# A change to a kernel

A Trainium2 kernel in raw Bass. Each change is traced through the code before it is run; then its result is given, and at the end why.

## The inputs

From the reference program:

~~~python
kernel_name = 'mk_hybrid_d1_jaxref_r8_0cd0e3'
~~~

The reference program's inputs, by name, type and shape:

~~~text
L0_attn_a_x: float32 [4, 512, 128]
L0_attn_a_proj_w: float32 [2, 128, 512]
L0_attn_a_proj_b: float32 [2, 512]
L0_attn_a_reto_w: float32 [2, 128, 128]
L0_attn_a_reto_b: float32 [2, 128]
L0_attn_a_ln1_g: float32 [2, 128]
L0_attn_a_ln1_b: float32 [2, 128]
L0_attn_a_ln2_g: float32 [2, 128]
L0_attn_a_ln2_b: float32 [2, 128]
L0_attn_a_ffn1_w: float32 [2, 128, 512]
L0_attn_a_ffn1_b: float32 [2, 512]
L0_attn_a_ffn2_w: float32 [2, 512, 128]
L0_attn_a_ffn2_b: float32 [2, 128]
L0_attn_a_lnf_g: float32 [128]
L0_attn_a_lnf_b: float32 [128]
L0_attn_b_Wq: float32 [16, 128, 8]
L0_attn_b_Wk: float32 [16, 128, 8]
L0_attn_b_Wv: float32 [16, 128, 8]
L0_attn_b_Wo: float32 [128, 128]
L0_attn_b_bo: float32 [128]
L0_ffn_gate_w: float32 [128, 8]
L0_ffn_w1: float32 [8, 128, 512]
L0_ffn_w3: float32 [8, 128, 512]
L0_ffn_w2: float32 [8, 512, 128]
~~~

## The kernel

This version passes the check below. Parts that the changes do not touch are left out, as marked.

~~~python
from contextlib import ExitStack
import numpy as np
import concourse.bass as bass
from concourse import mybir
ALU = mybir.AluOpType
ACT = mybir.ActivationFunctionType
F32 = mybir.dt.float32
F32R = mybir.dt.float32r
BF16 = mybir.dt.bfloat16
I32 = mybir.dt.int32
AX_X = mybir.AxisListType.X
P = 128
D = 128
NT = 16
SEQ = 4
TPS = NT // SEQ
L = TPS * P
LAYERS = 2
# ... lines 19 to 39 left out
C_ONES = C_G128 + 1
# ... lines 41 to 60 left out
LN0, LNF, LNM1, LNC, LNM2 = 0, 2 * LAYERS + 1, 2 * LAYERS + 2, 2 * LAYERS + 3, 2 * LAYERS + 4
TURNED = [n for n in range(9) if n not in (LN0, LNF)]
# ... lines 63 to 83 left out
    for layer in range(LAYERS):
# ... lines 85 to 124 left out
def mixer_kernel(nc, a_x, a_const, a_decay, a_proj_w, a_proj_bc, a_kv_b, a_reto_w, a_reto_b, a_lng, a_lnb,
                 a_lnf, a_ffn1_w, a_ffn1_b, a_ffn2_w, a_ffn2_b, a_wqkv, a_wo, a_bo,
                 a_gate_w, a_w1, a_w3, a_w2, a_out):
    with ExitStack() as ctx:
# ... lines 129 to 132 left out
        def sem(name):
            return ctx.enter_context(nc.semaphore(name))
# ... lines 135 to 143 left out
        lnf = sb("lnf", [P, 2, D])
# ... lines 145 to 148 left out
        ffn2_b = sb("ffn2_b", [1, LAYERS, D])
# ... lines 150 to 158 left out
        X = sb("X", [P, NT, D])
        R = sb("R", [P, NT, D])
        xn = sb("xn", [P, NT, D])
# ... lines 162 to 181 left out
        qkt_att = R[:, 0:2 * TPS, :].rearrange("p (a i) n -> p a (i n)", a=2)
# ... lines 183 to 218 left out
        PB = ps("PB", [P, 2, 512])
        PC = ps("PC", [P, 2, 512])
# ... lines 221 to 224 left out
        ones_row = const[0:1, C_ONES:C_ONES + P]
# ... lines 226 to 229 left out
        in_ffn = sem("in_ffn")
# ... lines 231 to 233 left out
        out_done = sem("out_done")
        filled = sem("filled")
        stack_fill = sem("stack_fill")
        parts_out = sem("parts_out")
        st_in = (sem("st_ina"), sem("st_inb"))
        max_out = sem("max_out")
        max_in = sem("max_in")
        v_chain = sem("v_chain")
        p_chain = sem("p_chain")
        xn_ready = sem("xn_ready")
        stats_sb = sem("stats_sb")
        nrm_sb = sem("nrm_sb")
        xn_act = sem("xn_act")
        ring_ps = sem("ring_ps")
        ring_sb = sem("ring_sb")
        pair_ps = sem("pair_ps")
        pair_sb = (sem("pair_sba"), sem("pair_sbb"))
        xl_ready = sem("xl_ready")
        qt_sb = sem("qt_sb")
        q2_sb = sem("q2_sb")
        q3_sb = sem("q3_sb")
        qg_sb = sem("qg_sb")
        kv_ps = sem("kv_ps")
        kv_sb = sem("kv_sb")
        vp_sb = sem("vp_sb")
        kg_sb = sem("kg_sb")
        sc_ps = sem("sc_ps")
        pm_sb = sem("pm_sb")
        re_ps = sem("re_ps")
        rg_sb = sem("rg_sb")
        state_sb = sem("state_sb")
        ro_ps = sem("ro_ps")
        ro_up = sem("ro_up")
        f1_ps = sem("f1_ps")
# ... lines 268 to 273 stand in the diff
        lg_e = sem("lg_e")
        w_hi = sem("w_hi")
        w_lo = sem("w_lo")
        m1a_ps = sem("m1a_ps")
        m1_ps = sem("m1_ps")
        m1_si = sem("m1_si")
        m1_sb = sem("m1_sb")
        m2_ps = sem("m2_ps")
        m2_up = sem("m2_up")
        att_const = sem("att_const")
        va_sb = sem("va_sb")
        mx_sb = sem("mx_sb")
        ex_ps = sem("ex_ps")
        ex_sb = sem("ex_sb")
        av_ps = sem("av_ps")
        ao_raw = sem("ao_raw")
        in_ret_n, in_ffn_n, in_att_n = 5 * 16, 10 * 16, 2 * 16
        block = ctx.enter_context(nc.Block())
        A = LAYERS * SEQ
        def wait_ring(eng, *key):
            eng.wait_ge(ring_sb, RING[key] + 1)
        def wait_pair(eng, *key):
            eng.wait_ge(pair_sb[PAIR[key] % 2], PAIR[key] // 2 + 1)
        def wait_front(eng, what, c):
            if c >= A + 2:
                wait_pair(eng, what, c - A)
            else:
                wait_ring(eng, *front_key(what, c))
        @block.sync
        def _(sp):
            x_t = a_x.rearrange("(t p) d -> p t d", p=P)
            for s in range(SEQ):
                sp.dma_start(X[:, TPS * s:TPS * s + TPS, :], x_t[:, TPS * s:TPS * s + TPS, :]).then_inc(in_x[s], 16)
                if s == 0:
# ... lines 308 to 314 left out
            for b in range(2):
                for stack, fill in ((qst, zeros), (kst, ones)):
                    sp.dma_start(stack[KQ:KS, b, :].rearrange("r (h n) -> r h n", h=H),
                                 fill.unsqueeze(1).to_broadcast([KS - KQ, H, L])).then_inc(stack_fill, 16)
            sp.dma_start(decay[:, :, :], a_decay.rearrange("p (h n) -> p h n", h=H)).then_inc(in_decay, 16)
            sp.dma_start(reto_w[:, :, :], a_reto_w.rearrange("l d n -> d l n")).then_inc(in_ffn, 16)
            sp.dma_start(reto_b[:, :, :], a_reto_b.rearrange("(a l) n -> a l n", a=1)).then_inc(in_ffn, 16)
            sp.dma_start(lnf[:, :, :], a_lnf.partition_broadcast(P)).then_inc(in_ffn, 16)
            sp.dma_start(ffn1_w, a_ffn1_w.rearrange("l d n -> d l n")).then_inc(in_ffn, 16)
            sp.dma_start(ffn1_b[:, :, :], a_ffn1_b.rearrange("p (l f) -> p l f", l=LAYERS)).then_inc(in_ffn, 16)
            for layer in range(LAYERS):
                sp.dma_start(ffn2_w[:, layer, :, :],
                             a_ffn2_w[layer].rearrange("(f p) n -> p f n", p=P)).then_inc(in_ffn, 16)
            sp.dma_start(ffn2_b[:, :, :], a_ffn2_b.rearrange("(a l) n -> a l n", a=1)).then_inc(in_ffn, 16)
            sp.dma_start(gate_w[:, :], a_gate_w).then_inc(in_ffn, 16)
            sp.dma_start(bo[:, :], a_bo.rearrange("(a n) -> a n", a=1)).then_inc(in_ffn, 16)
            def stacks(c):
# ... lines 332 to 340 left out
                if 2 <= c < LAYERS * SEQ + 2:
                    sp.wait_ge(sc_ps, 2 * TPS * (c - 1))
                if c >= LAYERS * SEQ + 2:
                    sp.wait_ge(ex_ps, NV * (c - 1 - LAYERS * SEQ))
                for u in range(NP3):
                    r = slice(NP3 * HD * u, NP3 * HD * (u + 1))
                    q = parts_dram[b, 0:NP3, 0].rearrange("i (k h) n -> i k (h n)", h=H)
                    k = parts_dram[b, u:u + NP3, 1].rearrange("i (k h) n -> i k (h n)", h=H)
                    sp.dma_start(qst[r, b, :], q).then_inc(st_in[b], 16)
                    sp.dma_start(kst[r, b, :], k).then_inc(st_in[b], 16)
                sp.dma_start(qst[KQ:KQ + NP3, b, :], qst[KQ + 8:KQ + 8 + NP3, b, :]).then_inc(st_in[b], 16)
            def expert_w13(m, e):
                n = m * E + e
                if n >= 2:
                    sp.wait_ge(w_lo, n - 1)
                    sp.wait_ge(w_hi, n - 1)
                sp.dma_start(w13[n % 2][:, 0, :], a_w1[e]).then_inc(in_w13[n % 2], 16)
                sp.dma_start(w13[n % 2][:, 1, :], a_w3[e]).then_inc(in_w13[n % 2], 16)
            def expert_w2(m, e):
                n = m * E + e
                if n >= 2:
                    sp.wait_ge(m2_ps, SEQ * (n - 1))
                sp.dma_start(w2[n % 2], a_w2[e].rearrange("(f p) d -> p f d", p=P)).then_inc(in_w2[n % 2], 16)
            def maxima(g):
                b = (g // NG) % 2
                o = (g % NG) * HG * L
                wait_pair(sp, "mx", g)
                if g >= 1:
                    sp.wait_ge(max_in, 16 * g)
                sp.dma_start(max_dram, mxT).then_inc(max_out, 16)
                sp.wait_ge(max_out, 16 * (g + 1))
                sp.dma_start(qst[KQ:KQ + NP3, b, o:o + HG * L], max_dram.rearrange("(i h) n -> i (h n)", h=HG)
                             ).then_inc(max_in, 16)
# ... lines 374 to 384 stand in the diff
            sp.dma_start(wqkv, a_wqkv.rearrange("c d n -> d c n")).then_inc(in_att, 16)
            sp.dma_start(wo, a_wo).then_inc(in_att, 16)
            for e in range(2, E):
                expert_w13(0, e)
                expert_w2(0, e)
            expert_w13(1, 0)
            expert_w13(1, 1)
            stacks(A)
            stacks(A + 1)
            expert_w2(1, 0)
            expert_w2(1, 1)
            for g in range(NG * SEQ):
                maxima(g)
                if g % NG == 0 and 1 <= g // NG < SEQ - 1:
                    stacks(A + g // NG + 1)
            for e in range(2, E):
                expert_w13(1, e)
                expert_w2(1, e)
            o_t = a_out.rearrange("(t p) d -> p t d", p=P)
            for s in range(SEQ):
                sp.wait_ge(m2_up, 2 * SEQ * E - SEQ + s + 1)
                sp.dma_start(o_t[:, TPS * s:TPS * s + TPS, :], X[:, TPS * s:TPS * s + TPS, :]).then_inc(out_done, 16)
            sp.wait_ge(out_done, 16 * SEQ)
        @block.gpsimd
        def _(pool):
            nc.gpsimd.memset(pm[0:KS - KQ, 0:2, 0:L // 2], 0.0).then_inc(filled, 1)
            pool.wait_ge(filled, 1)
            nc.gpsimd.memset(ones[0:NP3, :], 1.0).then_inc(filled, 1)
            pool.wait_ge(filled, 2)
            nc.gpsimd.memset(vp, 0.0)
            def first_rest(c):
                wait_front(pool, "k", c)
                nc.gpsimd.tensor_tensor(qkt_ret if c < A else qkt_att, qkf[:, :, :], qkp[:, 0, :, :],
                                        ALU.subtract).then_inc(qt_sb, 1)
            def second_rest(c):
                pool.wait_ge(q2_sb, c + 1)
                nc.gpsimd.tensor_tensor(qkp[:, 2, :, :], qkt_ret if c < A else qkt_att, qkp[:, 1, :, :],
                                        ALU.subtract).then_inc(q3_sb, 1)
            def part_rests(c):
                first_rest(c)
                second_rest(c)
            def link(ins):
                p_chain_n[0] += 1
                ins.then_inc(p_chain, 1)
                pool.wait_ge(p_chain, p_chain_n[0])
            p_chain_n = [0]
            def norm_factors(b):
                pool.wait_ge(stats_sb, b + 1)
                if b >= 1:
                    pool.wait_ge(xn_act, b)
                v, y, z, w = (nrm[:, k, :] for k in range(4))
                link(nc.gpsimd.tensor_scalar(v, mvr[:, b % 2, :, 1], EPS, None, ALU.add))
                link(nc.gpsimd.tensor_scalar(y.bitcast(I32), v.bitcast(I32), -0.5, float(0x5f3759df),
                                             ALU.mult, ALU.add))
                for _ in range(3):
                    link(nc.gpsimd.tensor_tensor(z, y, y, ALU.mult))
                    link(nc.gpsimd.tensor_tensor(z, z, v, ALU.mult))
                    link(nc.gpsimd.tensor_scalar(z, z, -0.5, 1.5, ALU.mult, ALU.add))
                    link(nc.gpsimd.tensor_tensor(y, y, z, ALU.mult))
                link(nc.gpsimd.tensor_tensor(w, y, mvr[:, b % 2, :, 0], ALU.mult))
                nc.gpsimd.tensor_scalar(w, w, -1.0, None, ALU.mult).then_inc(nrm_sb, 1)
            def decay_k(g):
                pool.wait_ge(kv_sb, g + 1)
                if g >= 2:
                    pool.wait_ge(re_ps, g - 1)
                nc.gpsimd.tensor_copy(
                    vp[:, g % 2, :, :].rearrange("p a (g r) -> p a g r", g=HG)[:, :, :, 0:HD],
# ... lines 452 to 457 stand in the diff
                wait_ring(pool, "turn", (LNM1, LNM2)[m], s)
                nc.gpsimd.tensor_tensor(xl[:, s * L:(s + 1) * L], xT[:, t % 2, :],
                                        xh[:, s * L:(s + 1) * L].bitcast(F32), ALU.subtract).then_inc(xl_ready, 1)
            def low_weights(n):
                pool.wait_ge(in_w13[n % 2], 32 * (n // 2 + 1))
                pool.wait_ge(w_hi, n + 1)
                if n >= 2:
                    pool.wait_ge(m1_ps, SEQ * FB * (n - 1))
                nc.gpsimd.tensor_tensor(w13l[:, n % 2, :, :], w13[n % 2],
                                        w13h[:, n % 2, :, :].bitcast(F32), ALU.subtract).then_inc(w_lo, 1)
            pool.wait_ge(in_const, 16)
            part_rests(0)
            for layer in range(LAYERS):
                for s in range(SEQ):
                    if s + 1 < SEQ:
                        first_rest(layer * SEQ + s + 1)
                    decay_k(layer * NT + s * TPS)
                    if s + 1 < SEQ:
                        second_rest(layer * SEQ + s + 1)
                    decay_k(layer * NT + s * TPS + 1)
                    if s >= 1:
                        norm_factors(layer * SEQ + s - 1)
                    for k in range(2, TPS):
                        decay_k(layer * NT + s * TPS + k)
# ... lines 482 to 487 stand in the diff
            nc.gpsimd.memset(va[:, :, :, :], 0.0).then_inc(va_zero, 1)
            pool.wait_ge(va_zero, 1)
            for j in range(TPS):
# ... lines 491 to 498 stand in the diff
                if m == 0:
                    part_rests(A)
                    part_rests(A + 1)
                    for s in range(2, SEQ):
                        part_rests(A + s)
        @block.vector
        def _(dve):
            chain = [0]
            def link(ins):
                chain[0] += 1
                ins.then_inc(v_chain, 1)
                dve.wait_ge(v_chain, chain[0])
            def bc(ap, shape, axis):
                return ap.unsqueeze(axis).to_broadcast(shape)
            def norm(n, s, src, out, count=1):
                tiles = count * TPS
                for k in range(tiles):
                    ins = nc.vector.bn_stats(st6[:, k, :], src[:, TPS * s + k, :])
                link(ins)
                for k in range(tiles):
                    ins = nc.vector.bn_aggr(mv[:, k, :], st6[:, k, :])
                link(ins)
                v, y, z = (rs[:, i, 0:tiles] for i in range(3))
                link(nc.vector.tensor_scalar(v, mv[:, 0:tiles, 1], EPS, None, ALU.add))
                link(nc.vector.tensor_scalar(y.bitcast(I32), v.bitcast(I32), -0.5, float(0x5f3759df),
                                             ALU.mult, ALU.add))
                for _ in range(3):
                    link(nc.vector.tensor_tensor(z, y, y, ALU.mult))
                    link(nc.vector.scalar_tensor_tensor(out=z, in0=z, scalar=-0.5, in1=v, op0=ALU.mult,
                                                        op1=ALU.mult))
                    link(nc.vector.scalar_tensor_tensor(out=y, in0=z, scalar=1.5, in1=y, op0=ALU.add,
                                                        op1=ALU.mult))
                for k in range(tiles):
                    t = TPS * s + k
                    ins = nc.vector.tensor_scalar(out[:, t, :], src[:, t, :], mv[:, k, 0:1], y[:, k:k + 1],
# ... lines 534 to 539 stand in the diff
                def keys_values(t):
                    g = layer * NT + t
                    dve.wait_ge(kv_ps, g + 1)
                    if g >= 2:
                        dve.wait_ge(re_ps, g - 1)
                        dve.wait_ge(kg_sb, g - 1)
                        dve.wait_ge(vp_sb, g - 1)
                    nc.vector.tensor_tensor(kvb[:, g % 2, :], PC[:, 0, 0:2 * D], kv_b[:, layer, :],
                                            ALU.add).then_inc(kv_sb, 1)
                def decay_q(s):
                    c = layer * SEQ + s
                    wait_front(dve, "q", c)
                    if c >= 2:
                        dve.wait_ge(re_ps, TPS * (c - 1))
                    nc.vector.tensor_tensor(
                        qgT[:, c % 2, :].rearrange("p (t n) -> p t n", t=TPS),
                        qkf[:, 0, :].rearrange("p (t n) -> p t n", t=TPS),
                        bc(const[:, C_GQ:C_GQ + P], [P, TPS, P], 1), ALU.mult).then_inc(qg_sb, 1)
                def decay_scores(t, u):
                    g = layer * NT + t
                    dve.wait_ge(sc_ps, 2 * g + u + 1)
                    src = PA if u == 0 else PB
                    nc.vector.tensor_tensor(pm[:, 2 * (g % 2) + u, :],
                                            src[:, :, :].rearrange("p b n -> p (b n)"),
                                            decay[:, 8 * u:8 * u + 8, :].rearrange("p h n -> p (h n)"),
                                            ALU.mult).then_inc(pm_sb, 1)
                def gate(t):
                    g = layer * NT + t
                    c = g // TPS
                    dve.wait_ge(re_ps, g + 1)
                    wait_ring(dve, "xo", layer, t // TPS)
                    if g >= 2:
                        dve.wait_ge(ro_ps, g - 1)
                    nc.vector.tensor_tensor(rgT[:, g % 2, :], PC[:, 1, 0:P],
                                            sxT[:, c % 2, (t % TPS) * P:(t % TPS + 1) * P],
                                            ALU.mult).then_inc(rg_sb, 1)
                    if t % TPS < TPS - 1:
                        link(nc.vector.tensor_tensor(dst[:, :], PC[:, 1, P:2 * P], const[:, C_BLK:C_BLK + P],
                                                     ALU.mult))
                        if t % TPS == 0:
                            ins = nc.vector.tensor_copy(state[:, g % 2, :], dst[:, :])
                        else:
                            ins = nc.vector.scalar_tensor_tensor(
                                out=state[:, g % 2, :], in0=state[:, (g - 1) % 2, :],
                                scalar=const[:, C_G128:C_G128 + 1], in1=dst[:, :], op0=ALU.mult, op1=ALU.add)
                        ins.then_inc(state_sb, 1)
                        dve.wait_ge(state_sb, c * (TPS - 1) + t % TPS + 1)
                def add_out(t):
                    g = layer * NT + t
                    dve.wait_ge(ro_ps, g + 1)
                    nc.vector.tensor_tensor(R[:, t, :], PC[:, 1, 0:D], R[:, t, :], ALU.add).then_inc(ro_up, 1)
                    dve.wait_ge(ro_up, g + 1)
                    ins = nc.vector.bn_stats(str_[:, t % TPS, :], R[:, t, :])
                    if t % TPS == TPS - 1:
                        link(ins)
                        c = g // TPS
                        if c >= 2:
                            dve.wait_ge(nrm_sb, c - 1)
                        for k in range(TPS):
                            ins = nc.vector.bn_aggr(mvr[:, c % 2, k, :], str_[:, k, :])
                        ins.then_inc(stats_sb, 1)
                decay_q(0)
                if layer == 0:
                    dve.wait_ge(in_x[2], 16)
                    dve.wait_ge(in_x[3], 16)
                    norm(LN0, 2, X, R, 2)
                    norm(1, 2, R, xn, 2)
                    dve.wait_ge(in_decay, 16)
                    dve.wait_ge(in_ffn, in_ffn_n)
                    dve.wait_ge(stack_fill, 4 * 16)
                for t in range(NT + 2):
                    if t < NT:
                        keys_values(t)
                        if t % TPS == 2 and t // TPS + 1 < SEQ:
                            decay_q(t // TPS + 1)
                        decay_scores(t, 0)
                    if t >= 2:
                        add_out(t - 2)
                    if t < NT:
                        decay_scores(t, 1)
# ... lines 620 to 642 stand in the diff
                wait_ring(dve, "router", m, s)
                link(nc.vector.tensor_reduce(lgm[:, :], lg[:, :, :], AX_X, ALU.max))
                nc.vector.tensor_tensor(lgd[:, :, :], lg[:, :, :], bc(lgm[:, :], [P, TPS, E], 2),
                                        ALU.subtract).then_inc(lg_d, 1)
                for k in range(TPS):
                    for o, op in ((cgt, ALU.is_gt), (cge, ALU.is_ge)):
                        ins = nc.vector.tensor_tensor(o[:, k, :, :], bc(lg[:, k, :], [P, E, E], 1),
                                                      bc(lg[:, k, :], [P, E, E], 2), op)
                link(ins)
                flat = cge.rearrange("p k a b -> p k (a b)")
                link(nc.vector.tensor_tensor(flat, flat, bc(const[:, C_TRI:C_TRI + E * E], [P, TPS, E * E], 1),
                                             ALU.mult))
                link(nc.vector.tensor_tensor(cgt, cgt, cge, ALU.max))
                nc.vector.tensor_reduce(rank[:, :, :], cgt, AX_X, ALU.add).then_inc(routed, 1)
                dve.wait_ge(routed, c + 1)
                dve.wait_ge(lg_e, c + 1)
                w = wi[:, TPS * s:TPS * s + TPS, :]
                link(nc.vector.scalar_tensor_tensor(out=w, in0=rank[:, :, :], scalar=2.0, in1=lge[:, :, :],
                                                    op0=ALU.is_lt, op1=ALU.mult))
                link(nc.vector.tensor_reduce(wsum[:, :], w, AX_X, ALU.add))
                link(nc.vector.reciprocal(wsum[:, :], wsum[:, :]))
                link(nc.vector.tensor_tensor(w, w, bc(wsum[:, :], [P, TPS, E], 2), ALU.mult))
            def round_weights(n):
                dve.wait_ge(in_w13[n % 2], 32 * (n // 2 + 1))
                if n >= 2:
                    dve.wait_ge(m1_ps, SEQ * FB * (n - 1))
                    dve.wait_ge(w_lo, n - 1)
                nc.vector.tensor_copy(w13h[:, n % 2, :, :], w13[n % 2]).then_inc(w_hi, 1)
            def experts(m):
                def add_expert(e, s):
                    b = (m * E + e) * SEQ + s
                    dve.wait_ge(m2_ps, b + 1)
                    if e >= 1:
                        dve.wait_ge(m2_up, b - SEQ + 1)
                    for k in range(TPS):
                        t = TPS * s + k
                        ins = nc.vector.scalar_tensor_tensor(
                            out=X[:, t, :], in0=PC[:, b % 2, k * D:(k + 1) * D], scalar=wi[:, t, e:e + 1],
                            in1=X[:, t, :], op0=ALU.mult, op1=ALU.add)
                    ins.then_inc(m2_up, 1)
                    if e == E - 1 and m == 0:
                        dve.wait_ge(m2_up, b + 1)
                        norm(LNC, s, X, xn)
                route(m, 0)
                prev = None
                for e in range(E):
                    for s in range(SEQ):
                        b = (m * E + e) * SEQ + s
                        for f in range(FB):
# ... lines 692 to 696 left out
                            nc.vector.tensor_tensor(hT[:, b % 2, f, :], silu_a[:, g % 2, :],
                                                    PB[:, g % 2, :], ALU.mult).then_inc(m1_sb, 1)
# ... lines 699 to 706 left out
            def attention():
# ... lines 708 to 724 left out
                def minus_max(g):
# ... lines 726 to 729 left out
                    link(nc.vector.tensor_scalar(mxb[:, :, 0, :], rmax[:, :, :], -1.0, None, ALU.mult))
                    link(nc.vector.scalar_tensor_tensor(out=mxr[:, :, :], in0=rmax[:, :, :], scalar=-1.0,
                                                        in1=mxb[:, :, 0, :], op0=ALU.mult, op1=ALU.subtract))
                    link(nc.vector.tensor_copy(mxb[:, :, 1, :], mxr[:, :, :]))
                    link(nc.vector.tensor_tensor(mxb[:, :, 2, :], mxr[:, :, :], mxb[:, :, 1, :], ALU.subtract))
# ... lines 735 to 737 left out
                def weigh(s, b):
# ... lines 739 to 741 left out
                    link(nc.vector.reciprocal(rden[:, b, :, :, :], o[:, :, :, HG * HD:HG * HD + HG]))
                    for c in range(2):
                        a = 2 * b + c
                        ins = nc.vector.tensor_tensor(
                            xn[:, TPS * s:TPS * s + TPS, HG * HD * a:HG * HD * (a + 1)].rearrange(
                                "p i (g k) -> p i g k", g=HG),
                            PA[:, n % 2, :].rearrange("p (i c g k) -> p i c g k", i=TPS, c=2, k=HD)[:, :, c, 0:HG, :],
                            bc(rden[:, b, :, c, :], [P, TPS, HG, HD], 3), ALU.mult)
                    ins.then_inc(pair_sb[n % 2], 1)
                def add_out(s):
                    n = PAIR[("wo", s)]
                    dve.wait_ge(pair_ps, n + 1)
                    r = slice(TPS * s, TPS * s + TPS)
                    nc.vector.tensor_tensor(X[:, r, :], PA[:, n % 2, :].rearrange("p (i n) -> p i n", i=TPS),
                                            X[:, r, :], ALU.add).then_inc(pair_sb[n % 2], 1)
                    wait_pair(dve, "wo", s)
                    norm(LNM2, s, X, xn)
# ... lines 759 to 780 left out
            for s in range(2):
                dve.wait_ge(in_x[s], 16)
                norm(LN0, s, X, R)
                norm(1, s, R, xn)
# ... lines 785 to 798 left out
        def _(act):
# ... lines 800 to 840 left out
                turn(n, s, ring("turn", n, s)).then_inc(ring_sb, 1)
            def logits(m, s):
                c = m * SEQ + s
                plain_turn((LNM1, LNM2)[m], s)
                src = ring("router", m, s)
                if c >= 1:
                    act.wait_ge(routed, c)
                nc.scalar.activation(lg[:, :, :].rearrange("p k e -> p (k e)"), src[:, 0:TPS * E],
                                     ACT.Copy).then_inc(ring_sb, 1)
            def exp_logits(m, s):
                act.wait_ge(lg_d, m * SEQ + s + 1)
                nc.scalar.activation(lge[:, :, :], lgd[:, :, :], ACT.Exp).then_inc(lg_e, 1)
            def normalize(layer, s):
                act.wait_ge(nrm_sb, layer * SEQ + s + 1)
                for k in range(TPS):
                    t = TPS * s + k
                    ins = nc.scalar.activation(xn[:, t, :], R[:, t, :], ACT.Identity, bias=nrm[:, 3, k:k + 1],
                                               scale=nrm[:, 1, k:k + 1])
                ins.then_inc(xn_act, 1)
            def retention(layer):
                for s in range(SEQ):
                    c = layer * SEQ + s
                    if s + 1 < SEQ:
                        front(c + 1)
                    else:
                        plain_turn(2 + 2 * layer, 0)
                    nc.scalar.activation(sxT[:, c % 2, :], ring("xo", layer, s), ACT.Silu,
                                         bias=proj_bc[:, layer, 3:4]).then_inc(ring_sb, 1)
                    if s >= 1:
                        normalize(layer, s - 1)
            def feed_forward(layer):
                for s in range(SEQ):
                    b = layer * SEQ + s
# ... lines 874 to 880 stand in the diff
                    if s == 0:
                        normalize(layer, SEQ - 1)
                    if s + 1 < SEQ:
                        plain_turn(2 + 2 * layer, s + 1)
                    elif layer + 1 < LAYERS:
                        front((layer + 1) * SEQ)
                    else:
                        logits(0, 0)
            def experts(m):
                exp_logits(m, 0)
                for e in range(E):
                    for s in range(SEQ):
                        for f in range(FB):
                            g = ((m * E + e) * SEQ + s) * FB + f
                            act.wait_ge(m1a_ps, g + 1)
                            if g >= 2:
                                act.wait_ge(m1_sb, g - 1)
                            nc.scalar.activation(silu_a[:, g % 2, :], PA[:, g % 2, :], ACT.Silu).then_inc(m1_si, 1)
                            if e == 0 and s + 1 < SEQ and f == 1:
                                logits(m, s + 1)
                        if e == 0 and s + 1 < SEQ:
                            exp_logits(m, s + 1)
                if m == 0:
                    front(A)
                    front(A + 1)
            def attention():
                def run(uses):
                    for use in uses:
                        what, s = use[:2]
                        if what in ("max", "tr", "wo"):
                            continue
                        n = PAIR[use]
                        act.wait_ge(pair_ps, n + 1)
# ... lines 914 to 936 left out
                def exps(s, v):
# ... lines 938 to 943 left out
                    nc.scalar.activation(pt[:, u % 4, :, 0:w], (PB, PC)[u % 2][:, :, 0:w], ACT.Exp,
# ... lines 945 to 967 left out
        def _(pe):
            mm = nc.tensor.matmul
# ... lines 970 to 979 left out
            def turns(n, s, bank):
# ... lines 981 to 984 left out
                for k in range(TPS):
                    ins = nc.tensor.transpose(bank[:, k * P:(k + 1) * P], xn[:, TPS * s + k, :], ident)
# ... lines 987 to 989 left out
            def channels(c, what, bank):
# ... lines 991 to 993 left out
                return mm(bank, w, xT[:, turn_no(*front_key("turn", c)[1:]) % 2, :], start=True, stop=True)
            def token_values(s, bank):
                wait_front(pe, "turn", A + s)
                x = xT[:, turn_no(LNC, s) % 2, :]
                for k in range(TPS):
                    ins = mm(bank[:, k * P:(k + 1) * P], x[:, k * P:(k + 1) * P], wqkv[:, 2, :], start=True,
# ... lines 1000 to 1008 left out
            def route(m, s):
                n = (LNM1, LNM2)[m]
                plain_turn(n, s)
                bank = ring("router", m, s)
                wait_ring(pe, "turn", n, s)
                for k in range(TPS):
                    ins = mm(bank[:, k * E:(k + 1) * E], xT[:, turn_no(n, s) % 2, k * P:(k + 1) * P], gate_w[:, :],
                             start=True, stop=True)
                ins.then_inc(ring_ps, 1)
            def retention(layer):
# ... lines 1019 to 1021 left out
                def gate_input(s):
                    x = xT[:, turn_no(1 + 2 * layer, s) % 2, :]
                    mm(ring("xo", layer, s), proj_w[:, layer, 3 * D:4 * D], x, start=True,
                       stop=True).then_inc(ring_ps, 1)
                def keys_values(t):
# ... lines 1027 to 1029 left out
                    mm(PC[:, 0, 0:2 * D], tile_x(t), proj_w[:, layer, D:3 * D], start=True,
                       stop=True).then_inc(kv_ps, 1)
                def scores(t, u):
# ... lines 1033 to 1037 left out
                    for h in range(8 * u, 8 * u + 8):
                        k = h % 8
                        o = h * L + (t % TPS) * P
                        ins = mm((PA, PB)[u][:, k // 4, (k % 4) * P:(k % 4 + 1) * P], kst[:, c, o:o + P],
                                 qst[:, c, o:o + P], start=True, stop=True)
                    ins.then_inc(sc_ps, 1)
                def retain(t):
# ... lines 1045 to 1056 left out
                    if not first:
                        pe.wait_ge(qg_sb, g // TPS + 1)
                        mm(PC[:, 1, 0:P], state[:, (g - 1) % 2, :],
                           qgT[:, (g // TPS) % 2, (t % TPS) * P:(t % TPS + 1) * P], start=True, stop=False,
                           skip_group_check=True)
                    for h in range(H):
                        a, k = divmod(h, HG)
                        ins = mm(PC[32 * a:32 * a + 32, 1, 0:P], vp[:, g % 2, a, 32 * k:32 * k + 32],
                                 pm[:, 2 * (g % 2) + h // 8, (h % 8) * P:(h % 8 + 1) * P],
                                 start=first and k == 0, stop=k == HG - 1, skip_group_check=True)
                    if t % TPS < TPS - 1:
                        ins = mm(PC[:, 1, P:2 * P], kg[:, g % 2, :], kvb[:, g % 2, D:2 * D], start=True, stop=True,
                                 skip_group_check=True)
                    ins.then_inc(re_ps, 1)
                def project_out(t):
# ... lines 1072 to 1077 left out
                        pe.wait_ge(ro_up, g)
                    mm(PC[:, 1, 0:D], rgT[:, g % 2, :], reto_w[:, layer, :], start=True, stop=False)
                    mm(PC[:, 1, 0:D], ones_row, reto_b[:, layer, :], start=False, stop=True).then_inc(ro_ps, 1)
                def ahead(s):
                    if s + 1 < SEQ:
                        front(layer * SEQ + s + 1)
                    else:
                        plain_turn(2 + 2 * layer, 0)
                ahead(0)
                for t in range(NT + 2):
                    if t < NT:
                        if t % TPS == 0:
                            gate_input(t // TPS)
                        keys_values(t)
                        scores(t, 0)
                    if t >= 2:
                        project_out(t - 2)
                    if t < NT:
                        scores(t, 1)
                    if 1 <= t < NT + 1:
                        retain(t - 1)
                    if t % TPS == TPS - 1 and t + 1 < NT:
                        ahead(t // TPS + 1)
            def feed_forward(layer):
                def up(s):
                    wait_ring(pe, "turn", 2 + 2 * layer, s)
                    x = xT[:, turn_no(2 + 2 * layer, s) % 2, :]
                    for f in range(FB):
                        g = (layer * SEQ + s) * FB + f
                        if g >= 4:
                            pe.wait_ge(f1_sb, g - 3)
                        mm((PA, PB)[f // 2][:, f % 2, :], ffn1_w[:, layer, f * P:(f + 1) * P], x, start=True,
                           stop=True).then_inc(f1_ps, 1)
# ... lines 1111 to 1125 stand in the diff
                for s in range(SEQ):
                    if s + 1 < SEQ:
                        plain_turn(2 + 2 * layer, s + 1)
                        up(s + 1)
                    elif layer + 1 < LAYERS:
                        front((layer + 1) * SEQ)
                    down(s)
# ... lines 1133 to 1139 stand in the diff
                    b = n * SEQ + s
                    pe.wait_ge(in_w2[n % 2], 16 * (n // 2 + 1))
                    pe.wait_ge(m1_sb, (b + 1) * FB)
                    if b >= 2:
                        pe.wait_ge(m2_up, b - 1)
                    for k in range(TPS):
                        for f in range(FB):
                            ins = mm(PC[:, b % 2, k * D:(k + 1) * D], hT[:, b % 2, f, k * P:(k + 1) * P],
                                     w2[n % 2][:, f, :], start=f == 0, stop=f == FB - 1)
                    ins.then_inc(m2_ps, 1)
                prev = None
                for e in range(E):
                    n = m * E + e
                    pe.wait_ge(w_hi, n + 1)
                    pe.wait_ge(w_lo, n + 1)
                    for s in range(SEQ):
                        if e == 0:
                            wait_ring(pe, "turn", (LNM1, LNM2)[m], s)
                            pe.wait_ge(xl_ready, m * SEQ + s + 1)
                        x = slice(s * L, (s + 1) * L)
                        for f in range(FB):
                            g = (n * SEQ + s) * FB + f
                            c = slice(f * P, (f + 1) * P)
                            for k, (bank, read, done) in enumerate(((PA, m1_si, m1a_ps), (PB, m1_sb, m1_ps))):
                                if g >= 2:
                                    pe.wait_ge(read, g - 1)
                                mm(bank[:, g % 2, :], w13h[:, n % 2, k, c], xh[:, x], start=True, stop=False)
                                mm(bank[:, g % 2, :], w13h[:, n % 2, k, c], xl[:, x], start=False, stop=False)
                                ins = mm(bank[:, g % 2, :], w13l[:, n % 2, k, c], xh[:, x], start=False, stop=True)
                                ins.then_inc(done, 1)
                            if e == 0 and s + 1 < SEQ and f == 1:
                                route(m, s + 1)
                            if f == 1 and prev is not None:
# ... lines 1173 to 1182 left out
            def attention():
                def head(h, c, o, n):
                    return slice(h * L + o, h * L + o + n)
                def max_scores(g, n):
                    i, h = max_unit(g, n)
                    s = g // NG
                    bank = pair("max", g, n)
                    pe.wait_ge(st_in[s % 2], 7 * 16 * ((A + s) // 2 + 1))
                    w = (i + 1) * P
                    mm(bank[:, i * P:w], idb[:, :], mqb[:, :], start=True, stop=False, skip_group_check=True)
                    o = h * L
                    mm(bank[:, 0:w], qst[:, s % 2, o + i * P:o + w], kst[:, s % 2, o:o + w],
                       start=False, stop=True, skip_group_check=True).then_inc(pair_ps, 1)
                def turn_max(g):
                    bank = pair("mx", g)
                    pe.wait_ge(mx_sb, g + 1)
                    for i in range(TPS):
                        ins = nc.tensor.transpose(bank[0:NP3 * HG, i * P:(i + 1) * P], mxf[:, i, :], ident)
                    ins.then_inc(pair_ps, 1)
                def exp_scores(s, v):
# ... lines 1203 to 1209 left out
                    bank = (PB, PC)[u % 2]
                    for k in range(2):
                        mm(bank[:, k, 0:P], idb[:, :], mkb[:, :], start=True, stop=False, skip_group_check=True)
                    for k in range(2):
                        o = (2 * p + k) * L + j * P
                        ins = mm(bank[:, k, 0:w], kst[:, s % 2, o:o + P], qst[:, s % 2, o:o + w],
                                 start=False, stop=True, skip_group_check=True)
                    ins.then_inc(ex_ps, 1)
                def weighted(u):
# ... lines 1219 to 1226 left out
                    for k in range(2):
# ... lines 1228 to 1230 left out
                        ins = mm((P6, P7)[a // 2][r:r + 64, j * P:L], va[:, j, a, 64 * g:64 * g + 64],
# ... lines 1232 to 1234 left out
                def turn_weighted(s, b):
                    bank = pair("tr", s, b)
                    pe.wait_ge(ao_raw, 2 * s + b + 1)
                    for i in range(TPS):
                        ins = nc.tensor.transpose(bank[:, i * P:(i + 1) * P], aor[:, b, i * P:(i + 1) * P], ident)
                    ins.then_inc(pair_ps, 1)
                def turn_out(s):
                    bank = pair("ao", s)
                    wait_pair(pe, "tr", s, 0)
                    wait_pair(pe, "tr", s, 1)
                    for i in range(TPS):
                        ins = nc.tensor.transpose(bank[:, i * P:(i + 1) * P], xn[:, TPS * s + i, :], ident)
                    ins.then_inc(pair_ps, 1)
                def project(s):
                    bank = pair("wo", s)
                    wait_pair(pe, "ao", s)
                    for i in range(TPS):
                        o = bank[:, i * D:(i + 1) * D]
                        mm(o, aoT[:, i * P:(i + 1) * P], wo, start=True, stop=False)
                        ins = mm(o, ones_row, bo[:, :], start=False, stop=True)
# ... lines 1255 to 1292 left out
            pe.wait_ge(in_ffn, in_ffn_n)
# ... lines 1294 to 1301 left out
def kernel(**inputs):
# ... lines 1303 to 1314 left out
    arrays = {
# ... lines 1316 to 1325 left out
        "lnf": np.stack([a["L0_attn_a_lnf_g"], a["L0_attn_a_lnf_b"]]),
# ... lines 1327 to 1329 left out
        "ffn2_b": a["L0_attn_a_ffn2_b"],
# ... lines 1331 to 1348 left out
~~~

## The check

Each version is built for the chip and then run in the instruction-level simulator with its race detector on. The run must end, and the outputs must be finite and agree with the reference within bounds. A version can fail by a data race, a semaphore race, a deadlock, NaN or inf, wrong values, a read of memory that it has not written, or a refusal by the build. The simulator fills memory that was never written with NaN and refuses most reads of bytes that still belong to an earlier tile. The race detector takes semaphore waits and drains, with what follows from them, as order. Queue order serves between TensorE's matmuls and transposes, except in the row-tile case below; on another engine it does not order a compute instruction's write after an earlier compute instruction's read, whatever the distance. It also counts as data races, when nothing orders them, two engines on one PSUM bank and 32-partition quadrant, reads included; two matmuls from different row tiles of one tiling mode into one bank and quadrant; and two Pool instructions in which different Q7 cores both read or both write the same 16 partitions, the cores being counted from each operand's start partition. A wait on an engine's compute instruction covers its earlier compute instructions. Most reads of SBUF or PSUM bytes last written under another tensor's name are refused, padding included.

## Change 1, to the kernel above

~~~diff
--- before.py
+++ after.py
@@ -268,6 +268,8 @@
         f1_sb = sem("f1_sb")
         f2_ps = sem("f2_ps")
         f2_up = sem("f2_up")
+        lnf_sb = sem("lnf_sb")
+        left_sb = sem("left_sb")
         lg_d = sem("lg_d")
         routed = sem("routed")
         va_zero = sem("va_zero")
@@ -374,11 +376,11 @@
             for c in range(LAYERS * SEQ):
                 stacks(c)
                 if c == SEQ:
-                    sp.wait_ge(f2_ps, NT)
+                    sp.wait_ge(f2_ps, SEQ)
                     expert_w13(0, 0)
             sp.wait_ge(kv_ps, LAYERS * NT)
             expert_w13(0, 1)
-            sp.wait_ge(f2_ps, LAYERS * NT)
+            sp.wait_ge(f2_ps, LAYERS * SEQ)
             expert_w2(0, 0)
             sp.wait_ge(kv_sb, LAYERS * NT)
             expert_w2(0, 1)
@@ -452,6 +454,13 @@
                     kvb[:, g % 2, D:2 * D].rearrange("p (a g k) -> p a g k", a=NG, g=HG)).then_inc(vp_sb, 1)
                 nc.gpsimd.tensor_tensor(kg[:, g % 2, :], kvb[:, g % 2, 0:D], const[:, C_GK:C_GK + P],
                                         ALU.mult).then_inc(kg_sb, 1)
+            def leave_blocks(s):
+                pool.wait_ge(lnf_sb, s + 1)
+                r = slice(TPS * s, TPS * s + TPS)
+                gain, shift = (lnf[:, k, :].unsqueeze(1).to_broadcast([P, TPS, D]) for k in range(2))
+                link(nc.gpsimd.tensor_tensor(xn[:, r, :], xn[:, r, :], gain, ALU.mult))
+                link(nc.gpsimd.tensor_tensor(xn[:, r, :], xn[:, r, :], shift, ALU.add))
+                nc.gpsimd.tensor_tensor(X[:, r, :], X[:, r, :], xn[:, r, :], ALU.add).then_inc(left_sb, 1)
             def low_input(m, s):
                 k = m * SEQ + s
                 t = turn_no((LNM1, LNM2)[m], s)
@@ -482,6 +491,7 @@
                 norm_factors(layer * SEQ + SEQ - 1)
                 if layer + 1 < LAYERS:
                     part_rests((layer + 1) * SEQ)
+            pool.wait_ge(in_ffn, in_ffn_n)
             low_weights(0)
             pool.wait_ge(rg_sb, LAYERS * NT)
             pool.wait_ge(re_ps, LAYERS * NT)
@@ -491,8 +501,11 @@
                 ins = nc.gpsimd.memset(
                     va[:, j, :, 0:HG * 65].rearrange("p a (g r) -> p a g r", g=HG)[:, :, :, HG * HD], 1.0)
             ins.then_inc(va_zero, 1)
+            leave_blocks(0)
             for m in range(2):
                 for s in range(SEQ):
+                    if m == 0 and s + 1 < SEQ:
+                        leave_blocks(s + 1)
                     low_input(m, s)
                 for n in range(m * E + 1, min((m + 1) * E + 1, 2 * E)):
                     low_weights(n)
@@ -534,6 +547,8 @@
                                                   ALU.subtract, ALU.mult)
                 if n in TURNED:
                     ins.then_inc(xn_ready, count)
+                elif n == LNF:
+                    ins.then_inc(lnf_sb, 1)
                 else:
                     link(ins)
             def retention(layer):
@@ -620,23 +635,23 @@
                     if 1 <= t < NT + 1:
                         gate(t - 1)
             def feed_forward(layer):
-                for t in range(NT):
-                    g = layer * NT + t
-                    dve.wait_ge(f2_ps, g + 1)
-                    nc.vector.tensor_tensor(R[:, t, :], PC[:, g % 2, 0:D], R[:, t, :], ALU.add).then_inc(f2_up, 1)
-                    if t % TPS == TPS - 1:
-                        s = t // TPS
-                        dve.wait_ge(f2_up, g + 1)
-                        if layer + 1 < LAYERS:
-                            norm(3 + 2 * layer, s, R, xn)
-                        else:
-                            leave_blocks(s)
-            def leave_blocks(s):
-                norm(LNF, s, R, xn)
-                r = slice(TPS * s, TPS * s + TPS)
-                link(nc.vector.tensor_tensor(xn[:, r, :], xn[:, r, :], bc(lnf[:, 0, :], [P, TPS, D], 1), ALU.mult))
-                link(nc.vector.tensor_tensor(xn[:, r, :], xn[:, r, :], bc(lnf[:, 1, :], [P, TPS, D], 1), ALU.add))
-                link(nc.vector.tensor_tensor(X[:, r, :], X[:, r, :], xn[:, r, :], ALU.add))
+                for s in range(SEQ):
+                    b = layer * SEQ + s
+                    r = slice(TPS * s, TPS * s + TPS)
+                    dve.wait_ge(f2_ps, b + 1)
+                    nc.vector.tensor_tensor(R[:, r, :], PC[:, b % 2, :].rearrange("p (k n) -> p k n", k=TPS),
+                                            R[:, r, :], ALU.add).then_inc(f2_up, 1)
+                    dve.wait_ge(f2_up, b + 1)
+                    if layer + 1 < LAYERS:
+                        norm(3 + 2 * layer, s, R, xn)
+                    else:
+                        norm(LNF, s, R, xn)
+                        if s >= 1:
+                            enter_experts(s - 1)
+                if layer + 1 == LAYERS:
+                    enter_experts(SEQ - 1)
+            def enter_experts(s):
+                dve.wait_ge(left_sb, s + 1)
                 norm(LNM1, s, X, xn)
             def route(m, s):
                 c = m * SEQ + s
@@ -874,7 +889,7 @@
                     for f in range(FB):
                         act.wait_ge(f1_ps, b * FB + f + 1)
                         if f == 0 and b >= 2:
-                            act.wait_ge(f2_ps, (b - 1) * TPS)
+                            act.wait_ge(f2_ps, b - 1)
                         src = (PA, PB)[f // 2][:, f % 2, :]
                         nc.scalar.activation(hT[:, b % 2, f, :], src, ACT.Gelu,
                                              bias=ffn1_b[:, layer, f:f + 1]).then_inc(f1_sb, 1)
@@ -1111,15 +1126,15 @@
                 def down(s):
                     b = layer * SEQ + s
                     pe.wait_ge(f1_sb, (b + 1) * FB)
+                    if b >= 2:
+                        pe.wait_ge(f2_up, b - 1)
                     for k in range(TPS):
-                        g = b * TPS + k
-                        if g >= 2:
-                            pe.wait_ge(f2_up, g - 1)
-                        bank = PC[:, g % 2, 0:D]
+                        bank = PC[:, b % 2, k * D:(k + 1) * D]
                         for f in range(FB):
                             mm(bank, hT[:, b % 2, f, k * P:(k + 1) * P], ffn2_w[:, layer, f, :], start=f == 0,
                                stop=False)
-                        mm(bank, ones_row, ffn2_b[:, layer, :], start=False, stop=True).then_inc(f2_ps, 1)
+                        ins = mm(bank, ones_row, ffn2_b[:, layer, :], start=False, stop=True)
+                    ins.then_inc(f2_ps, 1)
                 pe.wait_ge(pm_sb, 2 * NT * (layer + 1))
                 pe.wait_ge(ro_up, NT * (layer + 1))
                 up(0)
@@ -1133,7 +1148,7 @@
                 if layer + 1 == LAYERS:
                     route(0, 0)
                 pe.wait_ge(f1_sb, SEQ * FB * (layer + 1))
-                pe.wait_ge(f2_up, NT * (layer + 1))
+                pe.wait_ge(f2_up, SEQ * (layer + 1))
             def experts(m):
                 def down(e, s):
                     n = m * E + e
~~~

### Trace

1. The hunks, in order.
 - New semaphores `lnf_sb` and `left_sb`.
 - SP waits on `f2_ps` go from NT and LAYERS*NT to SEQ = 4 and LAYERS*SEQ = 8.
 - Pool gains `leave_blocks(s)`, which reads `lnf`, updates `xn` and `X`, waits on `lnf_sb` and increments `left_sb`.
 - Pool waits on `in_ffn` before `low_weights(0)`.
 - Pool calls `leave_blocks(0)`, then `leave_blocks(s + 1)` ahead of `low_input(0, s)` for s = 0..2.
 - DVE `norm` with n == LNF increments `lnf_sb` on its last instruction in place of a link.
 - DVE `feed_forward` takes one add per block from bank b % 2 of PC; `enter_experts(s)` waits on `left_sb` and then runs `norm(LNM1, s, X, xn)`.
 - ACT waits for `f2_ps` at b - 1.
 - PE `down` writes four 128-column pieces into PC bank b % 2, with one `f2_ps` increment per block, and waits `f2_up` at b - 1.
 - The PE closing wait becomes SEQ * (layer + 1).

2. Do the block counts of `f2_ps` agree? Each `down(s)` ends with one `ins.then_inc(f2_ps, 1)`, so layer 0 leaves 4 and layer 1 leaves 8. SP waits for 4 and 8. DVE waits for b + 1, so 1 at b = 0, 5 at b = 4 and 8 at b = 7. ACT at b = 2 waits for 1, the last reader of `hT[:, 0]` from b = 0; at b = 7 it waits for 6, covering b = 5. The increment rides on the last matmul of the block, and matmuls complete in program order as the Trainium skill's TensorE page states. The counts agree.

3. Is the packed PC bank legal? Four pieces of 128 fp32 make 512 columns, 2 KiB, exactly one bank. Each piece opens with `start=f == 0`, which clears the written bits of the whole bank but no data, per the skill's PSUM page. Piece k is closed by its bias matmul before piece k + 1 opens, so no open sum loses its bits. Banks alternate with b: `down` at b = 2 waits `f2_up` ≥ 1, the read of b = 0; at b = 7 it waits for 6, the read of b = 5. While PE writes bank b % 2, DVE may read the other bank. No collision follows.

4. Are the new Pool operands legal? `xn`, `X` and `lnf` are SBUF tensors, and the broadcasts are stride-zero reads. `lnf` is loaded under `in_ffn`, and Pool now has `pool.wait_ge(in_ffn, in_ffn_n)`, with in_ffn_n = 160. The printed transfers count reto_w, reto_b, lnf, ffn1_w, ffn1_b, two ffn2_w, ffn2_b, gate_w and bo, ten in all, 160. The two multiply/add steps are separated by Pool links, and the last add carries `left_sb`. `lnf_sb` on the last `tensor_scalar` of `norm` covers the earlier ones. DVE reads `X` for LNM1 only after `left_sb`. Data order for one block holds.

5. Could DVE scratch `rs`, `mv` and `st6` suffer where LNF lost its link? After `norm(LNF, 1)` comes `enter_experts(0)`, writing `st6` with bn_stats; its last reader was already linked. Writes of `mv` by the next bn_aggr follow the linked bn_stats, which comes after the unlinked `tensor_scalar` on the same queue; a wait on a later instruction covers earlier ones. That closes.

6. Now the queue order across engines. DVE in layer 1 runs: LNF 0; LNF 1, enter 0; LNF 2, enter 1; LNF 3, enter 2; enter 3. Enter 3 waits `left_sb` ≥ 4. Only after `feed_forward(1)` returns can `experts(0)` start with `route(m, 0)`.
 Pool runs: leave 0; leave 1, low_input(0, 0); leave 2, low_input(0, 1); leave 3, low_input(0, 2); low_input(0, 3). The fourth `left_sb` therefore stands behind `low_input(0, 1)`.

7. Does the first `low_input` get through? It does `wait_ring(pool, "turn", LNM1, 0)`. ACT makes that turn in `logits(0, 0)` at the end of `feed_forward(1)`, and PE supplies it by `route(0, 0)` after `down(3)`. `down(3)` needs `f2_up` ≥ 6, given by block s = 1 of layer 1, before any blocked DVE step. The LNM1 norm of block 0 needs only `left_sb` ≥ 1. So `low_input(0, 0)` completes. Whether `low_weights(0)` ahead of it is served depends on the place of DVE's `round_weights(0)`, in omitted lines.

8. Does `low_input(0, 1)` get through? It waits for the ring entry ("turn", LNM1, 1). On ACT that entry comes only from `plain_turn((LNM1, LNM2)[m], s)` in `logits(0, 1)`, called in `experts(0)` under `if e == 0 and s + 1 < SEQ and f == 1`. Ahead of it in ACT's program order stands `exp_logits(m, 0)`, whose first line is `act.wait_ge(lg_d, m * SEQ + s + 1)`, that is `lg_d` ≥ 1.

9. Who gives `lg_d` 1? Only DVE's `route(0, 0)`, by `ALU.subtract).then_inc(lg_d, 1)`. DVE reaches it after enter 3, which needs `left_sb` 4. The cycle is:
 - DVE enter 3 waits for Pool leave 3;
 - Pool leave 3 stands behind `low_input(0, 1)`;
 - `low_input(0, 1)` waits for ACT's turn of LNM1 block 1;
 - ACT waits at `exp_logits(0, 0)` for `lg_d` 1;
 - `lg_d` 1 stands behind DVE enter 3.
 Before the change leave_blocks on DVE needed no Pool instruction, so the DVE queue reached `route` unaided.

10. Can another increment of `ring_sb` free Pool early? ACT's last increments before the stop are the turn and router entries of `logits(0, 0)`; the next would come in `logits(0, 1)`. The printed `ring_sb` increments sit on ACT, which is stopped. Enter 2 is served, because leave 2 precedes `low_input(0, 1)`, so the stop is exactly at `left_sb` = 3 with DVE wanting 4.

11. Weighing: the counts, the bank packing and the Pool operands hold. The wait cycle of step 9 does not depend on timing and would be met on every schedule, in the transition from layer 1's feed-forward to the first experts. No race or bad value seen ranks above it. The forecast is a hang.

Verdict before the run: it deadlocks (chance of passing: 4 in 100).

### Result

The version deadlocked.

~~~text
DeadlockException: Deadlock detected!
simulate(): machine quiescent with 64 timeline(s) still parked — deadlock:
  core 0 I-195: parked on SemWait { wait: SyncWait { sync_type: semaphore, id: 164, ant_name: Some("m2_ps"), wait_mode: sem_ge_imm, wait_value: Some(4), wait_reg: None }, receive_overhead_ns: 0 }
  core 0 I-2353: parked on SemWait { wait: SyncWait { sync_type: semaphore, id: 153, ant_name: Some("left_sb"), wait_mode: sem_ge_imm, wait_value: Some(4), wait_reg: None }, receive_overhead_ns: 7 }
  core 0 I-5247: parked on SemWait { wait: SyncWait { sync_type: semaphore, id: 154, ant_name: Some("lg_d"), wait_mode: sem_ge_imm, wait_value: Some(1), wait_reg: None }, receive_overhead_ns: 8 }
[cut]
~~~

## Trying a fix

Step 9 found it. The message's `left_sb` wait for 4 is DVE's `enter_experts(3)`, and its `lg_d` wait for 1 is ACT's `exp_logits(0, 0)`. Pool's unprinted line likely stands in `low_input(0, 1)`. All four `leave_blocks` must precede the `low_input` calls.

~~~diff
--- before.py
+++ after.py
@@ -502,9 +502,8 @@
                     va[:, j, :, 0:HG * 65].rearrange("p a (g r) -> p a g r", g=HG)[:, :, :, HG * HD], 1.0)
             ins.then_inc(va_zero, 1)
-            leave_blocks(0)
+            for s in range(SEQ):
+                leave_blocks(s)
             for m in range(2):
                 for s in range(SEQ):
-                    if m == 0 and s + 1 < SEQ:
-                        leave_blocks(s + 1)
                     low_input(m, s)
                 for n in range(m * E + 1, min((m + 1) * E + 1, 2 * E)):
~~~

Pool now needs only `lnf_sb` 1 to 4 to raise `left_sb` to 4, and DVE's LNF norms need no `low_input`. DVE then reaches `route(0, 0)` and frees ACT. `low_input(0, 0)` moves later; its turned input must survive, which rests on left-out waits for `xl_ready`. A race that the hang hid in the new Pool or packed PC code remains possible, but none is seen. Chance of passing: 87 in 100.

The patched version passed the check.

The run confirms that issuing all four blocks first cures the fault, in the simulator and not on a chip. It adds more order than needed. The try's "must precede the `low_input` calls" is too strong: only `low_input(0, 1)` and the later ones have to follow `leave_blocks(3)`. What is given up is the place that change 1 gave `low_input(0, 0)`, before blocks 2 and 3. The remark on `xl_ready` waits guessed at left-out lines.

## Why change 1 failed

The rule is in the code: each engine issues its waits in program order. Before the change DVE ran `leave_blocks` itself, so nothing that it needed to reach `route(0, 0)` stood behind a `low_input` on Pool. The Trainium skill's page on debugging hangs names unsatisfiable waits as a cause of hangs, so a chip would hang too (not run).

The trace in hindsight. The forecast of a hang was right, by the real cause. Step 9 decided it, with step 8 supplying ACT's place; the cycle they give holds. Step 9's word "unaided" holds only for the way from `leave_blocks` on, since DVE's earlier `add_out` and `keys_values` in `retention` wait for Pool's `nrm_sb`, `kg_sb` and `vp_sb`. Step 10's count of 3 for `left_sb` comes from the code, since the message prints only the value waited for. Step 7 left the service of `low_weights(0)` to omitted lines. The result settles it: SP, waiting for `m2_ps` at 4 in `expert_w2(0, 2)`, has already passed the `w_lo` and `w_hi` waits for 1 in `expert_w13(0, 2)`. The bank packing and operand checks of steps 3 to 5 concern lines that the patched version keeps, so its pass agrees with them in the simulator.

To carry over. When work moves from one in-order engine to another and is interleaved with that engine's existing waits, list every engine's order and check that no increment the old engine waits for stands behind a wait that can be met, directly or through other engines, only by what the old engine does after its own wait.
